# A change to a kernel

A Trainium2 kernel in raw Bass. Each change is traced through the code before it is run; then its result is given, and at the end why.

## The inputs

From the reference program:

~~~python
kernel_name = 'mk_adaln_d2_jaxref_r8_1eb60a'
~~~

The reference program's inputs, by name, type and shape:

~~~text
L0_attn_x: float32 [1, 2048, 128]
L0_attn_Wq: float32 [128, 128]
L0_attn_Wk: float32 [128, 128]
L0_attn_Wv: float32 [128, 128]
L0_attn_Wo: float32 [128, 128]
L0_attn_Wbet: float32 [128, 16]
L0_attn_Wf: float32 [128, 16]
L0_attn_norm_w: float32 [128]
L0_ffn_qw: float32 [128, 128]
L0_ffn_qb: float32 [128]
L0_ffn_kw: float32 [128, 32]
L0_ffn_kb: float32 [32]
L0_ffn_vw: float32 [128, 32]
L0_ffn_vb: float32 [32]
L0_ffn_ow: float32 [128, 128]
L0_ffn_ob: float32 [128]
L0_ffn_gate_w: float32 [128, 8]
L0_ffn_w1: float32 [8, 128, 256]
L0_ffn_w2: float32 [8, 256, 128]
L0_ffn_norm1_w: float32 [128]
L0_ffn_norm2_w: float32 [128]
L0_c: float32 [1, 128]
L0_wmod: float32 [128, 768]
L1_attn_Wq: float32 [8, 128, 128]
L1_attn_bq: float32 [8, 128]
L1_attn_Wk: float32 [8, 128, 128]
L1_attn_bk: float32 [8, 128]
L1_attn_Wv: float32 [8, 128, 128]
L1_attn_bv: float32 [8, 128]
L1_attn_Wo: float32 [8, 128, 128]
L1_attn_bo: float32 [8, 128]
L1_attn_ln1_s: float32 [8, 128]
L1_attn_ln1_b: float32 [8, 128]
L1_attn_Wf1: float32 [8, 128, 512]
L1_attn_bf1: float32 [8, 512]
L1_attn_Wf2: float32 [8, 512, 128]
L1_attn_bf2: float32 [8, 128]
L1_attn_ln2_s: float32 [8, 128]
L1_attn_ln2_b: float32 [8, 128]
L1_ffn_gate_w: float32 [8, 128]
L1_ffn_w1: float32 [8, 128, 352]
L1_ffn_w2: float32 [8, 352, 128]
L1_ffn_w3: float32 [8, 128, 352]
L1_c: float32 [1, 128]
L1_wmod: float32 [128, 768]
~~~

## The kernel

This version passes the check below. Parts that the changes do not touch are left out, as marked.

~~~python
import math
import struct
from contextlib import ExitStack
import concourse.bass as bass
from concourse import mybir
F32 = mybir.dt.float32
BF16 = mybir.dt.bfloat16
I32 = mybir.dt.int32
ALU = mybir.AluOpType
ACT = mybir.ActivationFunctionType
AX = mybir.AxisListType
P = 128
T = 2048
D = 128
NT = T // P
CH = 512
NC = T // CH
TPC = CH // P
H0, HD = 16, 8
NKV, REP = 4, 4
E0, F0 = 8, 256
CAP = int(1.25 * T * 2 / E0)
# ... lines 23 to 26 left out
        self.eng, self.sem, self.n = eng, sem, 0
    def link(self, ins):
        self.n += 1
        ins.then_inc(self.sem, 1)
        self.eng.wait_ge(self.sem, self.n)
# ... lines 32 to 34 left out
def build(nc, A, out):
    ctx = ExitStack()
    with ctx:
        def sb(name, shape, dt=F32, stack=ctx):
            return stack.enter_context(nc.sbuf_tensor(name, shape, dt))
        def sem(name):
            return ctx.enter_context(nc.semaphore(name))
        PS = ctx.enter_context(nc.psum_tensor("PS", [P, 8, CH], F32))
        X = sb("X", [P, NT, D])
        Y = sb("Y", [P, NT, D])
        XN = sb("XN", [P, NT, D])
        H = sb("H", [P, NT, D])
        HT = sb("HT", [P, T])
        ident = sb("ident", [P, P])
        st = sb("st", [P, NT, 6])
        ag = sb("ag", [P, NT, 2])
        vh = sb("vh", [P, NT])
        rs = sb("rs", [P, NT])
        mhalf = sb("mhalf", [P, NT])
        nm1 = sb("nm1", [P, NT])
        nb = sb("nb", [P, NT])
        modr = sb("modr", [P, 2, 6, D])
        modc = sb("modc", [P, 2, 6])
# ... lines 58 to 62 left out
        ch_v, ch_g, ch_a = sem("ch_v"), sem("ch_g"), sem("ch_a")
# ... lines 64 to 70 left out
        def norm_set(tag, **kw):
            s = {n: sem(f"s_{n}{tag}") for n in ("stat", "rstd", "normed", "normg", "turned", "feat", "tok") if n not in kw}
            s.update(kw)
            return s
        SM = norm_set("M")
        S4 = dict(SM, feat=sem("s_feat4"))
        def upto(k, c):
            return NC * k + c + 1
        def tiles(c):
            return range(TPC * c, TPC * c + TPC)
        def ts_(c):
            return slice(TPC * c, TPC * c + TPC)
        def cs(c):
            return slice(CH * c, CH * c + CH)
        def norm_stats(v, chain, S_, src, c, eps, rms):
            for t in tiles(c):
                last = v.bn_stats(st[:, t, :], src[:, t, :])
            chain.link(last)
            for t in tiles(c):
                last = v.bn_aggr(ag[:, t, :], st[:, t, :])
            chain.link(last)
            if rms:
                chain.link(v.tensor_tensor(vh[:, ts_(c)], ag[:, ts_(c), 0], ag[:, ts_(c), 0], ALU.mult))
                chain.link(v.tensor_tensor(vh[:, ts_(c)], vh[:, ts_(c)], ag[:, ts_(c), 1], ALU.add))
                v.tensor_scalar(vh[:, ts_(c)], vh[:, ts_(c)], eps, None, ALU.add).then_inc(S_["stat"], 1)
            else:
                v.tensor_scalar(vh[:, ts_(c)], ag[:, ts_(c), 1], eps, None, ALU.add).then_inc(S_["stat"], 1)
        def norm_rstd(g, chain, S_, k, c, rms):
            g.wait_ge(S_["stat"], upto(k, c))
            a = ts_(c)
            g.tensor_scalar(nm1[:, a], ag[:, a, 0], 0.0 if rms else -1.0, None, ALU.mult)
            chain.link(g.tensor_tensor(rs[:, a], vh[:, a], mhalf[:, a], ALU.pow))
            g.tensor_tensor(nb[:, a], nm1[:, a], rs[:, a], ALU.mult).then_inc(S_["rstd"], 1)
        def norm_pow(g, S_, k, c):
            g.wait_ge(S_["stat"], upto(k, c))
            g.tensor_tensor(rs[:, ts_(c)], vh[:, ts_(c)], mhalf[:, ts_(c)], ALU.pow).then_inc(S_["rstd"], 1)
        def v_norm_apply(v, S_, src, k, c):
            v.wait_ge(S_["rstd"], upto(k, c))
            for t in tiles(c):
                last = v.tensor_scalar(XN[:, t, :], src[:, t, :], ag[:, t, 0:1], rs[:, t:t + 1], ALU.subtract, ALU.mult)
            last.then_inc(S_["normed"], 1)
        def norm_apply(a, S_, src, k, c):
            a.wait_ge(S_["rstd"], upto(k, c))
            for t in tiles(c):
                last = a.activation(XN[:, t, :], src[:, t, :], ACT.Identity, scale=rs[:, t:t + 1],
                                    bias=nb[:, t:t + 1])
            last.then_inc(S_["normed"], 1)
        def norm_turn(pe, S_, k, c, free=None):
            pe.wait_ge(S_["normed"], upto(k, c))
            pe.sem_inc(S_["normg"], 1)
            if free:
                pe.wait_ge(*free)
            for j, t in enumerate(tiles(c)):
                last = pe.transpose(PS[:, 7, P * j:P * j + P], XN[:, t, :], ident[:, :])
            last.then_inc(S_["turned"], 1)
        def norm_feat(a, S_, k, c, scale, bias):
            a.wait_ge(S_["turned"], upto(k, c))
            return a.activation(HT[:, cs(c)], PS[:, 7, :], ACT.Identity, scale=scale, bias=bias).then_inc(S_["feat"], 1)
        def norm_tok(v, chain, S_, k, c, scale, bias):
            v.wait_ge(S_["normg"], upto(k, c))
            a = ts_(c)
            m = v.tensor_tensor(H[:, a, :], XN[:, a, :], scale.unsqueeze(1).to_broadcast([P, TPC, D]), ALU.mult)
            if bias is not None:
                chain.link(m)
                m = v.tensor_tensor(H[:, a, :], H[:, a, :], bias.unsqueeze(1).to_broadcast([P, TPC, D]), ALU.add)
            m.then_inc(S_["tok"], 1)
        norms_w = {n: sb("g_" + n, [P, w]) for n, w in (("n1r", D), ("n1c", 1), ("n2r", D))}
        gw = {n: sb("g_" + n, [P, w]) for n, w in
              (("qw", D), ("kw", NKV * HD), ("vw", NKV * HD), ("ow", D), ("vb", NKV * HD), ("ob", D), ("qb", 1), ("kb", 1))}
        gw.update(norms_w)
        gate0 = sb("gate0", [P, E0])
        gate1 = sb("gate1", [P, E1])
        logit0 = sb("logit0", [P, NT, E0])
        TERMS = ((0, 0), (0, 1), (1, 0), (1, 1), (0, 2), (2, 0), (1, 2))
        SELQ = sb("SELQ", [NKV * HD, 3, 2, P], BF16)
        SELK = sb("SELK", [P, 3, P], BF16)
        kf = sb("kf", [P, HD])
        kones = sb("kones", [P, 3])
        s_gw, s_sel, s_kone = sem("s_gw"), sem("s_sel"), sem("s_kone")
        a0 = ExitStack()
# ... lines 151 to 197 left out
        def hb(ap, x):
            return ap[:, HH * HD * x:HH * HD * (x + 1)].rearrange("p (h i) -> p i h", h=HH).unsqueeze(3).to_broadcast([P, HD, HH, SCOL])
        def sp_pre(sp):
            for c in range(NC):
                sp.dma_start(X[:, ts_(c), :], A["L0_attn_x"][0].rearrange("(p s) d -> p s d", p=P)[:, ts_(c), :]).then_inc(s_xc[c], 16)
# ... lines 203 to 215 left out
        def g_pre(g, chain):
            chain.link(g.memset(ident[:, :], 0.0))
# ... lines 218 to 221 left out
            g.memset(mhalf[:, :], -0.5)
            chain.link(g.memset(eps1[:, :], 1e-6))
            g.affine_select(out=ident[:, :], in_=ident[:, :], compare_op=ALU.not_equal, fill=1.0,
# ... lines 225 to 240 left out
        def pe_turn_x(pe, c):
            pe.wait_ge(SM["normed"], c + 1)
            pe.sem_inc(SM["normg"], 1)
            if c >= 2:
                pe.wait_ge(SM["feat"], c - 1)
            for j, t in enumerate(tiles(c)):
                last = pe.transpose(PS[:, 6 + c % 2, P * j:P * j + P], XN[:, t, :], ident[:, :])
            last.then_inc(SM["turned"], 1)
        def pe_qkv(pe, c):
            pe.wait_ge(s_w0, 7 * 16)
            pe.wait_ge(SM["feat"], c + 1)
            for s in tiles(c):
# ... lines 253 to 255 left out
                pe.matmul(PS[:, s % 4, 0:NQ + D], HT[:, P * s:P * s + P], WC[:, :], start=True, stop=True).then_inc(s_amm, 1)
# ... lines 257 to 268 left out
        def act_feat_x(a, c):
            a.wait_ge(SM["turned"], c + 1)
            a.wait_ge(s_modv, 1)
            a.activation(HT[:, cs(c)], PS[:, 6 + c % 2, :], ACT.Identity, scale=modc[:, 0, 1:2], bias=modc[:, 0, 0:1]).then_inc(SM["feat"], 1)
        def act_qkv(a, tokens):
            for s in tokens:
                a.wait_ge(s_amm, s + 1)
                a.activation(SG[:, s, :], PS[:, s % 4, 0:NQ], ACT.Sigmoid)
                a.activation(V0[:, s, :], PS[:, s % 4, NQ:NQ + D], ACT.Copy).then_inc(s_av, 1)
        def act_a0(a):
            norm_apply(a, SM, X, 0, 0)
            norm_apply(a, SM, X, 0, 1)
# ... lines 281 to 283 left out
            norm_apply(a, SM, X, 0, 2)
# ... lines 285 to 311 left out
        def v_pre(v, chain):
# ... lines 313 to 316 left out
            v.tensor_copy(scb[:, :], scol[:, 0:1].to_broadcast([P, P])).then_inc(s_sc, 1)
# ... lines 318 to 321 left out
            v.tensor_scalar(modc[:, 0, 1:2], COL[:, 0, 1:2], 1.0, None, ALU.add).then_inc(s_modv, 1)
# ... lines 323 to 352 left out
        def v_modcopy(v):
# ... lines 354 to 356 left out
            v.tensor_copy(modc[:, 1, :], COL[:, 1, :]).then_inc(s_modv, 1)
# ... lines 358 to 417 left out
        def act_o(a, s):
            a.wait_ge(s_red, hx(s, 1))
            a.activation(O[:, s, :, :], PS[:, 2 + s % 2, 0:H0 * SCOL], ACT.Copy).then_inc(s_ov, 1)
# ... lines 421 to 432 left out
        def pe_w(pe, s, x):
            pe.wait_ge(s_pr, hx(s, x))
            for i in range(HD):
                pe.matmul(PS[:, x, 0:HH * SCOL], ident[:, :], PR[:, i, heads(x), :].rearrange("p h c -> p (h c)"), start=i == 0, stop=False,
                          skip_group_check=True)
            pe.matmul(PS[:, x, 0:HH * SCOL].rearrange("p (h c) -> p h c", h=HH)[:, :, 0:HD], ident[:, :],
                      V0[:, s, HH * HD * x:HH * HD * (x + 1)].rearrange("p (h c) -> p h c", h=HH),
                      start=False, stop=True, skip_group_check=True).then_inc(s_w, 1)
# ... lines 441 to 489 left out
        def act_rep(a, i):
            a.wait_ge(s_state, hx(NT, 1))
            a.activation(*rep(i), ACT.Copy).then_inc(s_ra, 1)
        def v_rep(v, i):
            v.tensor_copy(*rep(i)).then_inc(s_repv, 1)
        def act_spread(a, k):
            a.wait_ge(s_rt, k + 1)
            a.wait_ge(s_qs, hx(NT - 2, 1))
            a.activation(big[:, CH * k:CH * k + CH], PS[:, 4 + k % 4, :], ACT.Copy).then_inc(s_ra, 1)
        def act_chain(a):
# ... lines 500 to 510 left out
            a.activation(S0t[:, 4:8, :, :].rearrange("p j h c -> p (j h c)"), PS[:, 1, :], ACT.Copy).then_inc(s_ra, 1)
# ... lines 512 to 533 left out
        def pe_corr(pe, s):
# ... lines 535 to 538 left out
            for j in range(HD):
                last = pe.matmul(o, ident[:, :], CP[s % 3][:, j, :, :].rearrange("p h c -> p (h c)"), start=False, stop=j == HD - 1,
                                 skip_group_check=True)
# ... lines 542 to 566 left out
        def act_sq(a, c):
            a.wait_ge(s_cs, TPC * (c + 1))
            a.activation(KN[:, ts_(c), :].rearrange("p t d -> p (t d)"), PS[:, 4 + c, :], ACT.Square).then_inc(s_sq, 1)
# ... lines 570 to 573 left out
        def act_ht(a, c):
            a.wait_ge(s_ot, c + 1)
            a.activation(HT[:, cs(c)], PS[:, c % 2, :], ACT.Copy).then_inc(s_otc, 1)
# ... lines 577 to 601 left out
        def v_scale(v, chain, c):
# ... lines 603 to 605 left out
            v.tensor_tensor(Y[:, ts_(c), :].rearrange("p s (h c) -> p (s h) c", h=H0),
                            PS[:, 4 + c, :].rearrange("p (g c) -> p g c", c=HD),
                            kn2[:, g].unsqueeze(2).to_broadcast([P, TPC * H0, HD]), ALU.mult).then_inc(s_on, 1)
# ... lines 609 to 695 left out
        def sp_gqa(sp):
            f = "L0_ffn_"
            for n in ("qw", "kw", "vw", "ow"):
                sp.dma_start(gw[n][:, :], A[f + n]).then_inc(s_gw, 16)
            for n, w in (("vb", "vb"), ("ob", "ob"), ("n1r", "norm1_w"), ("n2r", "norm2_w")):
                sp.dma_start(gw[n][:, :], A[f + w].partition_broadcast(P)).then_inc(s_gw, 16)
            sp.dma_start(gw["qb"][:, :], A[f + "qb"].rearrange("(p a) -> p a", a=1)).then_inc(s_gw, 16)
            for c in range(NC):
                sp.dma_start(gw["kb"][32 * c:32 * c + 32, :], A[f + "kb"].rearrange("(p a) -> p a", a=1)).then_inc(s_gw, 16)
            sp.dma_start(gate0[:, :], A["L0_ffn_gate_w"]).then_inc(R0["s_in"], 16)
            sp.dma_start(gw["n1c"][:, :], A[f + "norm1_w"].rearrange("(p a) -> p a", a=1)).then_inc(s_gw, 16)
# ... lines 707 to 717 left out
        def sp_stacks(sp):
            sp.wait_ge(s_ksp, 3)
            for n in range(3):
                for c in range(NC):
                    sp.dma_start(scr_k[n][:, cs(c)], KP[32 * c:32 * c + 32, n, :]).then_inc(s_scr, 16)
# ... lines 723 to 758 left out
        def g_gqa_pre(g, chain):
            chain.link(g.memset(VS[:, :, :, :], 0.0))
            g.tensor_copy(identb[:, :], ident[:, :]).then_inc(s_const2, 1)
# ... lines 762 to 767 left out
            for c in (2, 3):
                x = yq[:, cs(c)]
                g.wait_ge(s_qsp, QS_AT[c] + 1)
                g.tensor_tensor(x, x, QP[:, 0, cs(c)], ALU.subtract).then_inc(s_qsp, 1)
                g.wait_ge(s_qsp, QS_AT[c] + 3)
                g.tensor_tensor(QP[:, 2, cs(c)], x, QP[:, 1, cs(c)], ALU.subtract).then_inc(s_qsp, 1)
        ONES2 = float(struct.unpack("<f", struct.pack("<I", 0x3F803F80))[0])
        def pe_turn_q(pe, c):
            pe.wait_ge(SM["normed"], upto(1, c))
            pe.sem_inc(SM["normg"], 1)
            if c >= 2:
                pe.wait_ge(SM["feat"], upto(1, c - 2))
# ... lines 780 to 785 left out
        def pe_proj_q(pe, c):
            if c >= 2:
                pe.wait_ge(s_q32, c - 1)
            pe.matmul(PS[:, c % 2, :], gw["qw"][:, :], HT[:, cs(c)], start=True, stop=True).then_inc(s_b0q, 1)
# ... lines 790 to 793 left out
        def pe_qkv_g(pe, c):
            pe.wait_ge(SM["feat"], upto(1, c))
# ... lines 796 to 814 left out
        def act_stack(a, n):
            what, c, jj = STK[n]
            a.wait_ge(s_stk, n + 1)
            if what == "q":
                a.activation(QST[:, jj, cs(c)], PS[:, 2 + n % 2, :], ACT.Identity, bias=zero1[:, 0:1]).then_inc(s_stkc, 1)
            else:
                a.activation(KST[:, 0, cs(c)], PS[:, 2 + n % 2, :], ACT.Identity, bias=kones[:, 0:1]).then_inc(s_stkc, 1)
        def pe_gqa_pre(pe):
# ... lines 823 to 830 left out
            pe.wait_ge(SM["feat"], upto(1, 2))
            pe_proj_k(pe, 2)
            pe_proj_v(pe, 2)
            pe.wait_ge(SM["feat"], upto(1, 3))
# ... lines 835 to 843 left out
        def act_q32(a, c):
            a.wait_ge(s_b0q, c + 1)
            a.activation(yq[:, cs(c)], PS[:, c % 2, :], ACT.Identity, bias=gw["qb"][:, 0:1]).then_inc(s_q32, 1)
        def act_gqa_pre(a):
# ... lines 848 to 850 left out
            for c in range(NC):
                a.wait_ge(SM["turned"], upto(1, c))
                a.activation(HT[:, cs(c)], PS[:, 7 - 2 * (c % 2), :], ACT.Identity, scale=modc[:, 0, 4:5],
                             bias=modc[:, 0, 3:4]).then_inc(SM["feat"], 1)
# ... lines 855 to 859 left out
            a.activation(PV[:, :], PS[:, 4, :], ACT.Identity, bias=gw["kb"][:, 0:1]).then_inc(s_k32, 1)
# ... lines 861 to 876 left out
        def act_split_q(a, c):
# ... lines 878 to 880 left out
            a.activation(QP[:, 0, cs(c)], x, ACT.Copy).then_inc(s_qsp, 1)
            a.wait_ge(s_qsp, QS_AT[c] + 2)
            a.activation(QP[:, 1, cs(c)], x, ACT.Copy).then_inc(s_qsp, 1)
# ... lines 884 to 907 left out
        def pe_job(pe, job):
# ... lines 909 to 939 left out
            elif what == "turn_n":
                pe.wait_ge(SM["normed"], upto(2, u))
                pe.sem_inc(SM["normg"], 1)
# ... lines 943 to 946 left out
            elif what == "logits":
                pe.wait_ge(R0["s_in"], 16)
                pe.wait_ge(SM["feat"], upto(2, u))
# ... lines 950 to 956 left out
        def v_job(v, chain, job):
# ... lines 958 to 960 left out
            if what == "max":
# ... lines 962 to 967 left out
                else:
                    chain.link(r)
                    v.sem_inc(s_mfree, 1)
                    v.tensor_reduce(MM[:, :], MX[:, :, :, :, :].rearrange("p x j t k -> p (x j t) k"), AX.X, ALU.max).then_inc(s_mm, 1)
# ... lines 972 to 977 left out
            elif what == "turn_ao":
                if u == 0:
                    v.wait_ge(SM["tok"], NC)
                v.tensor_copy(AT[:, cs(u)], PS[:, b, :]).then_inc(s_atc, 1)
                v.wait_ge(s_atc, u + 1)
                v.sem_inc(s_mfree, 1)
            elif what == "ow":
# ... lines 985 to 991 left out
                if u != 0:
                    for c in ((0, 1) if u == 1 else (u,)):
                        v.wait_ge(SM["rstd"], upto(2, c))
                        v.tensor_tensor(XN[:, ts_(c), :], Y[:, ts_(c), :], rs[:, ts_(c)].unsqueeze(2).to_broadcast([P, TPC, D]),
                                        ALU.mult).then_inc(SM["normed"], 1)
            elif what == "turn_n":
                v.tensor_scalar(HT[:, cs(u)], PS[:, b, :], gw["n1c"][:, 0:1], None, ALU.mult).then_inc(SM["feat"], 1)
                v.wait_ge(SM["feat"], upto(2, u))
# ... lines 1000 to 1003 left out
            else:
# ... lines 1005 to 1008 left out
                v.tensor_tensor(ao, b7[:, :, :, 0:HD], RD[:, :, :].unsqueeze(3).to_broadcast([P, TPC, REP, HD]), ALU.mult).then_inc(s_ao, 1)
# ... lines 1010 to 1021 left out
        def sp_gqa_rows(sp):
            for u in range(NU):
                g, qc = u // NC, u % NC
                sp.wait_ge(s_nmp, u + 1)
                for a in range(3):
                    for x in range(2):
                        for jj in range(2):
                            at = 2 * 2 * TPC * a + 2 * TPC * x + TPC * jj
                            sp.dma_start(QST[64 * x + SK + a:64 * x + SK + a + 1, 2 * g + jj, cs(qc)].rearrange("r (t p) -> r t p", p=P),
# ... lines 1031 to 1033 left out
        def pe_values(pe, u, kt, half):
# ... lines 1035 to 1039 left out
            for j in range(REP):
                last = pe.matmul(PS[32 * j:32 * j + 32, 3, h], VS[:, kt, u // NC, :], PB[:, kt % 2, j, h],
                                 start=(kt == 0 and half == 0), stop=(kt == NT - 1 and half == 1),
                                 tile_position=(0, 32 * j), skip_group_check=True)
            if half:
                last.then_inc(s_pv, 1)
        def pe_gqa(pe):
            pe.wait_ge(s_vs, 1)
            for n, job in enumerate(first_jobs):
# ... lines 1049 to 1055 left out
            for u in range(NU):
                g, qc = u // NC, u % NC
                pe.wait_ge(s_row[u % 2], ROWS * (u // 2 + 1))
                for i in range(UM):
# ... lines 1060 to 1063 left out
                    for x in range(2):
                        r = slice(64 * x, 64 * x + SR)
                        pe.matmul(PS[:, (at + x) % 3, :], KST[r, g, P * kt:P * kt + P], QST[r, 2 * g + jj, cs(qc)],
# ... lines 1067 to 1078 left out
        AT = XN[:, :, :].rearrange("p s d -> p (s d)")
        def act_values(a, u):
# ... lines 1081 to 1083 left out
            a.activation(PV[:, :], PS[:, 3, :], ACT.Copy).then_inc(s_pvc, 1)
        def act_gqa(a):
            for u in range(NU):
                for kt in range(NT):
# ... lines 1088 to 1091 left out
                    for j in range(REP):
                        at = UI * u + REP * kt + j
                        a.wait_ge(s_qk, at + 1)
                        a.activation(PB[:, kt % 2, j, :], PS[:, at % 3, :], ACT.Exp, scale=HD ** -0.5).then_inc(s_exp, 1)
# ... lines 1096 to 1115 left out
        def bc(ap):
            return ap.unsqueeze(2).to_broadcast([P, NT, 8])
# ... lines 1118 to 1120 left out
        def v_top2(v, chain, r):
            L, t, m, k = r["L"], r["t"], r["m"], r["k"]
            for n, one in enumerate(("one", "two")):
# ... lines 1124 to 1128 left out
                chain.link(v.tensor_reduce(m[:, :], src[:, :, :], AX.X, ALU.max))
                chain.link(v.tensor_tensor(t[:, :, :], src[:, :, :], bc(m[:, :]), ALU.is_equal))
                chain.link(v.tensor_tensor(t[:, :, :], t[:, :, :], rank8[:, :].unsqueeze(1).to_broadcast([P, NT, 8]), ALU.mult))
                chain.link(v.tensor_reduce(k[:, :], t[:, :, :], AX.X, ALU.max))
                chain.link(v.tensor_tensor(r[one][:, :, :], t[:, :, :], bc(k[:, :]), ALU.is_equal))
        def pe_weights(pe, r):
            pe.wait_ge(r["s_w"], r["nth"])
            pe.transpose(PS[:, 5, 0:P], r["wt"][:, :, :].rearrange("p s e -> p (s e)"), ident[:, :]).then_inc(r["s_tr"], 1)
# ... lines 1137 to 1145 left out
        def weight_row(r, e):
            return r["scr"].rearrange("s e p -> e s p")[e].partition_broadcast(P)
        c0 = ExitStack()
        R0 = router("0", c0, E0, 1)
        W1 = sb("W1", [P, 2, F0], F32, c0)
        W2 = sb("W2", [P, 2, F0 // P, D], F32, c0)
        SB = sb("SB", [P, 2, NT, P], F32, c0)
# ... lines 1153 to 1159 stand in the diff
        s_h, s_g, s_hid, s_hfree = sem("s_h"), sem("s_g"), sem("s_hid"), sem("s_hfree")
        s_oc, s_ott, s_y = sem("s_oc"), sem("s_ott"), sem("s_y")
        M0 = F0 // P
        IT = NC * M0
        def g_rank(g, chain):
            for e in range(8):
                chain.link(g.memset(rank8[:, e:e + 1], float(8 - e)))
            chain.link(g.memset(below[:, :], 1.0))
            g.affine_select(out=below[:, :], in_=below[:, :], compare_op=ALU.is_ge, fill=0.0, base=-1,
                            pattern=[[1, P]], channel_multiplier=-1).then_inc(s_rk, 1)
# ... lines 1170 to 1172 left out
        def v_route0(v, chain, r):
            v.sem_inc(r["s_l"], 1)
            v.wait_ge(s_rk, 1)
# ... lines 1176 to 1187 left out
            chain.link(v.tensor_tensor(a[:, :, :], a[:, :, :], PS[:, 6, 0:8].unsqueeze(1).to_broadcast([P, NT, 8]), ALU.add))
# ... lines 1189 to 1191 left out
            chain.link(v.tensor_reduce(m[:, :], b[:, :, :], AX.X, ALU.add))
# ... lines 1193 to 1197 left out
        def pe_route0(pe, r):
            pe.wait_ge(r["s_cnt"], 1)
            pe.matmul(PS[:, 6, 0:8], below[:, :], r["two"][:, 0, :], start=True, stop=True).then_inc(r["s_cntd"], 1)
            for _ in range(3):
                pe.matmul(PS[:, 7, :], ident[:, :], HT[:, cs(0)], start=True, stop=True)
            pe_weights(pe, r)
        def sp_expert0(sp, e, k):
            sp.dma_start(W1[:, k, :], A["L0_ffn_w1"].rearrange("e d f -> d e f")[:, e, :] if isinstance(e, int)
                         else A["L0_ffn_w1"].rearrange("e d f -> d e f")[:, bass.ds(e, 1), :].rearrange("d e f -> d (e f)")).then_inc(s_ew[k], 16)
            w2 = A["L0_ffn_w2"].rearrange("e (m f) d -> f e m d", f=P)
            sp.dma_start(W2[:, k, :, :], w2[:, e, :, :] if isinstance(e, int)
                         else w2[:, bass.ds(e, 1), :, :].rearrange("f e m d -> f (e m) d")).then_inc(s_ew[k], 16)
# ... lines 1210 to 1213 left out
        def sp_moe0(sp, r):
# ... lines 1215 to 1218 left out
            with sp.Fori(0, E0 // 2 - 1) as i:
                for k in range(2):
                    sp.wait_ge(s_ewfree, k + 2)
                    sp_expert0(sp, i * 2 + (k + 2), k)
                    sp.wait_ge(s_sbfree, k + 1)
                    sp_row(sp, r, i * 2 + (k + 2), k)
                sp.sem_inc(s_ewfree, -2)
                sp.sem_inc(s_sbfree, -2)
        def pe_sums0(pe):
            for c in range(NC):
                pe.matmul(PS[:, c, :], ident[:, :], HT[:, cs(c)], start=True, stop=False, skip_group_check=True)
            pe.sem_inc(s_hfree, 4)
        def pe_row(pe, r):
            pe.wait_ge(r["s_pd"], r["nth"])
            for c in range(NC):
                for j, t in enumerate(tiles(c)):
                    last = pe.matmul(PS[:, 4 + c, P * j:P * j + P], ident[:, E0 * t:E0 * t + 1].to_broadcast([P, P]), r["wtT"][:, :],
# ... lines 1236 to 1238 left out
            return (NC + 1) * (r["nth"] - 1) + 1 + c + 1
        def act_row(a, r, B, c):
            a.wait_ge(r["s_tr"], row_at(r, c))
            a.activation(B[:, 0, ts_(c), :].rearrange("p t n -> p (t n)"), PS[:, 4 + c, :], ACT.Copy).then_inc(s_sb0[0], 4)
        def v_row(v, r, B, c):
            v.wait_ge(r["s_tr"], row_at(r, c))
# ... lines 1245 to 1279 stand in the diff
                    k, c = i // IT, i % IT // M0
                    if i % IT == 0:
                        v.wait_ge(s_sb0[k], 16)
                    v.wait_ge(s_g, i + 1)
                    v.tensor_tensor(HID[:, i % 4, :], HID[:, i % 4, :], SB[:, k, ts_(c), :].rearrange("p t n -> p (t n)"),
                                    ALU.mult).then_inc(s_hid, 1)
# ... lines 1286 to 1298 stand in the diff
        c0.close()
        d0 = ExitStack()
        G2B = sb("G2B", [P, CH], F32, d0)
        Y1, Y2 = sb("Y1", [P, CH], F32, d0), sb("Y2", [P, CH], F32, d0)
        N1, N2 = sb("N1", [P, TPC, D], F32, d0), sb("N2", [P, TPC, D], F32, d0)
        BS = sb("BS", [P, 2, TPC, 6], F32, d0)
# ... lines 1305 to 1310 left out
        Q1 = sb("Q1", [P, T], F32, d0)
# ... lines 1312 to 1318 left out
        s_k, s_v, s_q = sem("s_k"), sem("s_v"), sem("s_q")
        s_kr, s_ks, s_qe = sem("s_kr"), sem("s_ks"), sem("s_qe")
# ... lines 1321 to 1333 left out
        def sp_block(sp, b):
            k = b % 2
            for j, w in enumerate(("Wk", "Wv", "Wq", "Wo")):
# ... lines 1337 to 1339 left out
            for j, w in enumerate(COLS):
# ... lines 1341 to 1352 left out
        def pe_in(pe, b, j, c, bank, done, *free):
            pe.wait_ge(*((s_bx2, NC * (b - 1) + c + 1) if b else (S4["feat"], c + 1)))
            for f in free:
                pe.wait_ge(*f)
            pe.matmul(PS[:, bank, :], WA[:, b % 2, j, :], HT[:, cs(c)], start=True, stop=True).then_inc(done, 1)
# ... lines 1358 to 1364 left out
        def pe_wo(pe, b, c):
            pe.wait_ge(s_vv, NC * b + c + 1)
            pe.matmul(PS[:, OBANK[c], :], WO2[:, :], Q1[:, cs(c)], start=True, stop=True).then_inc(s_wo, 1)
        def pe_turn(pe, bank, src, done):
            for j in range(TPC):
                x = pe.transpose(PS[:, bank, P * j:P * j + P], src[:, P * j:P * j + P], ident[:, :])
# ... lines 1371 to 1451 left out
        def pe_out1(pe, c):
# ... lines 1453 to 1455 left out
            for j in range(TPC):
                x = pe.transpose(PS[:, c % 3, P * j:P * j + P], HT[:, CH * c + P * j:CH * c + P * j + P], ident[:, :])
            x.then_inc(s_bxt, 1)
        def pe_turn1(pe, c):
            pe.wait_ge(SM["normed"], upto(5, c))
            if c >= 2:
                pe.wait_ge(SM["feat"], upto(5, c - 2))
            for j, t in enumerate(tiles(c)):
                x = pe.transpose(PS[:, 3 + c % 2, P * j:P * j + P], XN[:, t, :], ident[:, :])
            x.then_inc(SM["turned"], 1)
        def pe_logits1(pe, c):
            pe.wait_ge(R1["s_in"], 16 + 16 * E1)
            pe.wait_ge(SM["feat"], upto(5, c))
            for t in tiles(c):
                x = pe.matmul(PS[:, 5, E1 * t:E1 * t + E1], HT[:, P * t:P * t + P], gate1[:, :], start=True, stop=True)
            if c == NC - 1:
# ... lines 1472 to 1484 stand in the diff
            pe_v(pe, b, 2, (s_qe, n + 2))
            pe_v(pe, b, 3)
            for _ in range(WARM):
# ... lines 1488 to 1493 stand in the diff
            for b in range(NB):
                pe_body(pe, b)
        KGROUPS = (slice(0, 1), slice(1, 3), slice(3, 4))
        def act_k(a, b, g):
            c = KGROUPS[g]
            n = c.stop - c.start
# ... lines 1500 to 1503 left out
        def act_qe(a, b, c):
            a.wait_ge(s_q, NC * b + c + 1)
            return a.activation(Q1[:, cs(c)], PS[:, QBANK[c], :], ACT.Exp, bias=col(b, BQ))
# ... lines 1507 to 1509 left out
        def act_x2(a, b, c):
            n = NC * b + c
            a.wait_ge(s_u2, n + 1)
            if b == NB - 1:
                a.wait_ge(s_ga, 1)
            a.activation(HT[:, cs(c)], PS[:, 7, :], ACT.Identity, scale=col(b, C2), bias=col(b, B2)).then_inc(s_bx2, 1)
        def act_inputs(a, chain, b):
# ... lines 1517 to 1531 stand in the diff
            a.preload_act_table_set("natural_log")
            a.wait_ge(s_ks, b + 1)
            for h in range(2):
                a.wait_ge(s_p, n + 2 * h + 2)
                c = slice(2 * CH * h, 2 * CH * h + 2 * CH)
# ... lines 1537 to 1542 stand in the diff
            a.wait_ge(s_wo, NC * b + c + 1)
            a.wait_ge(s_bo, b + 1)
            a.activation(ZR[:, c, :], PS[:, OBANK[c], :], ACT.Gelu_apprx_tanh, bias=GB[:, 0:1]).then_inc(s_g1, 1)
        def act_x1(a, b, c):
            n = NC * b + c
            a.wait_ge(s_u1, n + 1)
            if n >= 2:
                a.wait_ge(s_y2, n - 1)
            a.activation(X1[:, n % 2, :], PS[:, 2, :], ACT.Identity, scale=col(b, C1), bias=col(b, B1)).then_inc(s_bx1, 1)
# ... lines 1552 to 1590 left out
        def act_feat1(a, c):
            a.wait_ge(SM["turned"], upto(5, c))
            a.activation(HT[:, cs(c)], PS[:, 3 + c % 2, :], ACT.Identity, scale=modc[:, 1, 4:5], bias=modc[:, 1, 3:4]).then_inc(SM["feat"], 1)
        def v_k(v, chain, b, g):
            c = KGROUPS[g]
            v.wait_ge(s_kr, NC * b + c.stop)
            chain.link(v.scalar_tensor_tensor(out=RK[:, c, :], in0=EK[:, c, :], scalar=1.0, in1=RK[:, c, :],
                                              op0=ALU.min, op1=ALU.add, accum_out=acc[:, 1, g:g + 1]))
        def v_kv(v, b, g):
            c = KGROUPS[g]
            v.wait_ge(s_v, NC * b + c.stop)
            return v.scalar_tensor_tensor(out=EK[:, c, :], in0=PS[:, VBANK[c.start]:VBANK[c.start] + c.stop - c.start, :],
                                          scalar=col(b, BV), in1=RK[:, c, :],
                                          op0=ALU.add, op1=ALU.mult, accum_out=acc[:, 0, g:g + 1])
        def v_p(v, chain, b, c):
            v.wait_ge(s_qe, NC * b + c + 1)
            chain.link(v.tensor_scalar(Q1[:, cs(c)], Q1[:, cs(c)], -1.0, 1.0, ALU.add, ALU.add))
            v.scalar_tensor_tensor(out=Q1[:, cs(c)], in0=ZR[:, c, :], scalar=1.0, in1=Q1[:, cs(c)],
                                   op0=ALU.add, op1=ALU.min).then_inc(s_p, 1)
        def v_inputs(v, chain, b):
# ... lines 1611 to 1621 left out
            v.tensor_reduce(KS[:, 1:2], acc[:, 1, :], AX.X, ALU.add).then_inc(s_ks, 1)
# ... lines 1623 to 1632 left out
            chain.link(v.tensor_reduce(KS[:, 0:1], acc[:, 0, :], AX.X, ALU.add))
# ... lines 1634 to 1637 left out
        def v_y1(v, b, c):
# ... lines 1639 to 1642 left out
            v.tensor_tensor(Y1[:, :], ZR[:, c, :], HT[:, cs(c)], ALU.add).then_inc(s_y1, 1)
# ... lines 1644 to 1652 left out
        def v_apply(v, side, bank, N, rstd, used, done, n):
            v.wait_ge(rstd, n + 1)
# ... lines 1655 to 1662 left out
        def v_body(v, chain, b):
# ... lines 1664 to 1668 left out
            for m in range(NC):
# ... lines 1670 to 1679 left out
                if b == NB - 1 and m == NC - 1:
# ... lines 1681 to 1683 left out
                    v_norm_apply(v, SM, X, 5, 0)
# ... lines 1685 to 1688 left out
        def v_blocks(v, chain):
            v_inputs(v, chain, 0)
            for b in range(NB):
                if b == NB - 1:
                    v.wait_ge(s_lw[b % 2], LW * (b // 2 + 1))
                    v.tensor_scalar(CL[:, b % 2, C2:B2 + 1], CL[:, b % 2, C2:B2 + 1], modc[:, 1, 2:3], None, ALU.mult).then_inc(s_ga, 1)
# ... lines 1695 to 1714 left out
        def g_blocks(g):
            def g1(n):
                g.wait_ge(s_ep1, n + 1)
                g.tensor_tensor(RR[:, 0, :], VE[:, 0, :], mhalf[:, 0:TPC], ALU.pow).then_inc(s_r1, 1)
            def g2(n):
                g.wait_ge(s_ep2, n + 1)
                g.tensor_tensor(RR[:, 1, :], VE[:, 1, :], mhalf[:, 0:TPC], ALU.pow).then_inc(s_r2, 1)
# ... lines 1722 to 1747 left out
        OT1 = sb("OT1", [P, T], F32, e0)
# ... lines 1749 to 1754 left out
        def v_route1(v, chain, r):
            v_logits(v, chain, r)
            chain.link(v.tensor_reduce(r["m"][:, :], r["L"][:, :, :], AX.X, ALU.max))
# ... lines 1758 to 1762 left out
            chain.link(v.tensor_reduce(r["m"][:, :], r["p"][:, :, :], AX.X, ALU.add))
# ... lines 1764 to 1770 left out
        def sp_expert1(sp, e, k):
# ... lines 1772 to 1775 left out
            sp.dma_start(G1[:, k, :], of("w1")).then_inc(s_ew[k], 16)
            sp.dma_start(G3[:, k, :], of("w3")).then_inc(s_ew[k], 16)
            sp.dma_start(G2[:, k, 0:full // P, :], w2[0:full].rearrange("(m f) d -> f m d", f=P)).then_inc(s_ew[k], 16)
            sp.dma_start(G2[0:F1 - full, k, M1 - 1, :], w2[full:F1]).then_inc(s_ew[k], 16)
# ... lines 1780 to 1782 left out
        def sp_moe1(sp):
# ... lines 1784 to 1787 left out
            with sp.Fori(0, E1 // 2 - 1) as i:
# ... lines 1789 to 1795 left out
        def g_moe1(g, chain):
            with g.Fori(0, E1 // 2):
                n = chain.n
                for k in range(2):
                    g.wait_ge(s_sb0[k], 16)
                    for c in range(NC):
                        i = NC * k + c
                        g.wait_ge(s_xsfree, i + 1)
                        chain.link(g.tensor_tensor(XS[:, c % 2, :], HT[:, cs(c)],
                                                   SB1[:, k, ts_(c), :].rearrange("p t n -> p (t n)"), ALU.mult))
# ... lines 1806 to 1811 left out
        def pe_sums1(pe):
            pe.wait_ge(s_zero, 1)
            for c in range(NC):
                pe.matmul(PS[:, c, :], ident[:, :], zero[:, :], start=True, stop=False, skip_group_check=True)
            pe.sem_inc(s_xsfree, 2)
        def pe_moe1(pe):
            pe.wait_ge(s_sb0[0], 4 * NC)
            with pe.Fori(0, E1 // 2):
                for i in range(2 * IT1 + 2):
                    if i < 2 * IT1:
                        k, c, (f, w) = i // IT1, i % IT1 // M1, HTILES[i % M1]
                        if i % IT1 == 0:
                            pe.wait_ge(s_ew[k], EW1)
                        if i % M1 == 0:
                            pe.wait_ge(s_xs, i // M1 + 1)
                        if i >= 2:
                            pe.wait_ge(s_hid, i - 1)
                        b = 4 + 2 * (i % 2)
                        pe.matmul(PS[0:w, b, :], G1[:, k, f:f + w], XS[:, c % 2, :], start=True, stop=True).then_inc(s_h, 1)
                        last = pe.matmul(PS[0:w, b + 1, :], G3[:, k, f:f + w], XS[:, c % 2, :], start=True, stop=True)
                        last.then_inc(s_z3, 1)
                    if i >= 2:
# ... lines 1834 to 1836 left out
                        pe.wait_ge(s_hid, o + 1)
                        if m == M1 - 1:
                            pe.sem_inc(s_xsfree, 1)
                        pe.matmul(PS[:, c, :], G2[0:w, k, m, :], HG[0:w, o % 4, :], start=False, stop=False,
                                  skip_group_check=True).then_inc(s_hfree, 1)
                for s in s_ew:
                    pe.sem_inc(s, -EW1)
                pe.sem_inc(s_xs, -2 * NC)
                pe.sem_inc(s_hid, -2 * IT1)
        def act_moe1(a):
            with a.Fori(0, E1 // 2):
                for i in range(2 * IT1):
                    w = HTILES[i % M1][1]
                    a.wait_ge(s_h, i + 1)
                    a.wait_ge(s_hfree, i + 1)
                    if i in (3, IT1 + 3):
                        a.sem_inc(s_gwfree, 1)
                    a.activation(HG[0:w, i % 4, :], PS[0:w, 4 + 2 * (i % 2), :], ACT.Silu).then_inc(s_g, 1)
                a.sem_inc(s_h, -2 * IT1)
                a.sem_inc(s_hfree, -2 * IT1)
        def v_moe1(v):
            with v.Fori(0, E1 // 2):
                for i in range(2 * IT1):
                    w = HTILES[i % M1][1]
                    v.wait_ge(s_g, i + 1)
                    v.wait_ge(s_z3, i + 1)
                    v.tensor_tensor(HG[0:w, i % 4, :], HG[0:w, i % 4, :], PS[0:w, 5 + 2 * (i % 2), :], ALU.mult).then_inc(s_hid, 1)
                v.sem_inc(s_g, -2 * IT1)
                v.sem_inc(s_z3, -2 * IT1)
        def v_last(v):
            for c in range(NC):
                v.wait_ge(s_ott, NC + c + 1)
                v.tensor_tensor(X[:, ts_(c), :], X[:, ts_(c), :], PS[:, 4 + c, :].rearrange("p (t d) -> p t d", t=TPC),
                                ALU.add).then_inc(s_y, 1)
# ... lines 1871 to 1873 left out
        def _(sp):
# ... lines 1875 to 1877 left out
            sp_gqa_rows(sp)
            for b in range(2):
                sp_block(sp, b)
            sp.wait_ge(s_src, NC)
            sp_moe0(sp, R0)
            sp_blocks(sp)
# ... lines 1884 to 1890 stand in the diff
        def _(g):
            chain = Chain(g, ch_g)
            g_pre(g, chain)
            for c in range(NC):
                norm_rstd(g, chain, SM, 0, c, False)
            g_zero(g, chain)
# ... lines 1897 to 1899 left out
            for c in range(NC):
                norm_rstd(g, chain, SM, 1, c, False)
            g.wait_ge(SM["rstd"], 2 * NC)
            g.wait_ge(s_x1, NC)
            g_gqa_pre(g, chain)
            for c in range(NC):
                norm_tok(g, chain, SM, 1, c, modr[:, 0, 4, :], modr[:, 0, 3, :])
            g.wait_ge(s_const2, 1)
            g_rank(g, chain)
            g_neg(g, chain)
# ... lines 1910 to 1918 stand in the diff
            g.wait_ge(SM["feat"], 6 * NC)
            g_moe1(g, chain)
        @block.scalar
        def _(a):
            act_pre(a)
            act_a0(a)
            act_out(a)
            a.wait_ge(s_mod, 1)
            act_gqa_pre(a)
            act_gqa(a)
            act_route0(a, R0)
# ... lines 1930 to 1947 stand in the diff
            pe_chain(pe)
            pe.wait_ge(s_mod, 1)
            pe_out(pe)
            pe_gqa_pre(pe)
            pe_gqa(pe)
            pe_sums0(pe)
# ... lines 1954 to 1972 stand in the diff
            v_pre(v, chain)
            v_kones(v, chain)
            v_a0(v, chain)
            v_chain(v, chain)
            v.wait_ge(s_mod, 1)
            v_out(v, chain)
            v_gqa_pre(v, chain)
            v_gqa(v, chain)
# ... lines 1981 to 2001 stand in the diff
                v_row(v, R1, SB1, c)
            v_moe1(v)
            v_last(v)
NAMES = [
    "L0_attn_x", "L0_attn_Wq", "L0_attn_Wk", "L0_attn_Wv", "L0_attn_Wo", "L0_attn_Wbet", "L0_attn_Wf", "L0_attn_norm_w",
    "L0_ffn_qw", "L0_ffn_qb", "L0_ffn_kw", "L0_ffn_kb", "L0_ffn_vw", "L0_ffn_vb", "L0_ffn_ow", "L0_ffn_ob",
# ... lines 2008 to 2026 left out
~~~

## The check

Each version is built for the chip and then run in the instruction-level simulator with its race detector on. The run must end, and the outputs must be finite and agree with the reference within bounds. A version can fail by a data race, a semaphore race, a deadlock, NaN or inf, wrong values, a read of memory that it has not written, or a refusal by the build. The simulator fills memory that was never written with NaN and refuses most reads of bytes that still belong to an earlier tile.

## Change 1, to the kernel above

~~~diff
--- before.py
+++ after.py
@@ -1153,7 +1153,7 @@
         HID = sb("HID", [P, 4, CH], F32, c0)
         OT = sb("OT", [P, T], F32, c0)
         n2g = sb("n2g", [P, D], F32, c0)
-        s_rk, s_x2 = sem("s_rk"), sem("s_x2")
+        s_rk, s_sq3, s_rs3, s_x2 = sem("s_rk"), sem("s_sq3"), sem("s_rs3"), sem("s_x2")
         s_ewfree, s_sbfree = sem("s_ewfree"), sem("s_sbfree")
         s_ew = [sem(f"s_ew{k}") for k in range(2)]
         s_sb0 = [sem(f"s_sb{k}") for k in range(2)]
@@ -1245,35 +1245,86 @@
             v.tensor_copy(B[:, 0, ts_(c), :].rearrange("p t n -> p (t n)"), PS[:, 4 + c, :]).then_inc(s_sb0[0], 4)
         def pe_moe0(pe):
             pe.wait_ge(s_sb0[0], 4 * NC)
-            with pe.Fori(0, E0 // 2):
-                for i in range(2 * IT + 3):
-                    if i < 2 * IT:
-                        k, c, m = i // IT, i % IT // M0, i % M0
-                        if i % IT == 0:
-                            pe.wait_ge(s_ew[k], 32)
-                        if i >= 4:
-                            pe.wait_ge(s_hid, i - 3)
-                        pe.matmul(PS[:, 4 + i % 4, :], W1[:, k, P * m:P * m + P], HT[:, cs(c)], start=True, stop=True).then_inc(s_h, 1)
-                    if i >= 3:
-                        o = i - 3
-                        k, c, m = o // IT, o % IT // M0, o % M0
-                        pe.wait_ge(s_hid, o + 1)
-                        if o % IT == IT - 1:
-                            pe.sem_inc(s_sbfree, 1)
-                        pe.matmul(PS[:, c, :], W2[:, k, m, :], HID[:, o % 4, :], start=False, stop=False, skip_group_check=True).then_inc(s_hfree, 1)
-                for s in s_ew:
-                    pe.sem_inc(s, -32)
-                pe.sem_inc(s_hid, -2 * IT)
+            with pe.Fori(0, E0 // 2 - 1):
+                pe_pair0(pe, {})
+            pe_pair0(pe, {IT + 5: 0, IT + 7: 1, 2 * IT + 1: 2, 2 * IT + 2: 3})
+        def pe_pair0(pe, out_at):
+            for i in range(2 * IT + 3):
+                if i < 2 * IT:
+                    k, c, m = i // IT, i % IT // M0, i % M0
+                    if i % IT == 0:
+                        pe.wait_ge(s_ew[k], 32)
+                    if i >= 4:
+                        pe.wait_ge(s_hid, i - 3)
+                    pe.matmul(PS[:, 4 + i % 4, :], W1[:, k, P * m:P * m + P], HT[:, cs(c)], start=True, stop=True).then_inc(s_h, 1)
+                if i >= 3:
+                    o = i - 3
+                    k, c, m = o // IT, o % IT // M0, o % M0
+                    pe.wait_ge(s_hid, o + 1)
+                    if o % IT == IT - 1:
+                        pe.sem_inc(s_sbfree, 1)
+                    pe.matmul(PS[:, c, :], W2[:, k, m, :], HID[:, o % 4, :], start=False, stop=False, skip_group_check=True).then_inc(s_hfree, 1)
+                if i in out_at:
+                    pe_back0(pe, out_at[i])
+            for s in s_ew:
+                pe.sem_inc(s, -32)
+            pe.sem_inc(s_hid, -2 * IT)
+        BACK0 = (0, 1, 2, 6)
+        def pe_back0(pe, c):
+            pe.wait_ge(s_oc, c + 1)
+            for j, t in enumerate(tiles(c)):
+                last = pe.transpose(PS[:, BACK0[c], P * j:P * j + P], OT[:, P * t:P * t + P], ident[:, :])
+            last.then_inc(s_ott, 1)
         def act_moe0(a):
-            with a.Fori(0, E0 // 2):
+            with a.Fori(0, E0 // 2 - 1):
                 for i in range(2 * IT):
-                    a.wait_ge(s_h, i + 1)
-                    a.wait_ge(s_hfree, i + 1)
-                    if i in (3, IT + 3):
-                        a.sem_inc(s_ewfree, 1)
-                    a.activation(HID[:, i % 4, :], PS[:, 4 + i % 4, :], ACT.Gelu).then_inc(s_g, 1)
+                    act_gelu0(a, i)
                 a.sem_inc(s_h, -2 * IT)
                 a.sem_inc(s_hfree, -2 * IT)
+            for i in range(2 * IT):
+                act_gelu0(a, i)
+                if i == IT + 4:
+                    act_sum0(a, 0)
+                if i == IT + 6:
+                    act_sum0(a, 1)
+            act_sq0(a, 0)
+            act_sum0(a, 2)
+            act_sq0(a, 1)
+            act_sum0(a, 3)
+            act_sq0(a, 2)
+            act_sq0(a, 3)
+            a.sem_inc(s_h, -2 * IT)
+            a.sem_inc(s_hfree, -2 * IT)
+        def act_gelu0(a, i):
+            a.wait_ge(s_h, i + 1)
+            a.wait_ge(s_hfree, i + 1)
+            if i in (3, IT + 3):
+                a.sem_inc(s_ewfree, 1)
+            a.activation(HID[:, i % 4, :], PS[:, 4 + i % 4, :], ACT.Gelu).then_inc(s_g, 1)
+        def act_sum0(a, c):
+            a.wait_ge(s_hfree, 4 + IT + M0 * (c + 1))
+            a.activation(OT[:, cs(c)], PS[:, c, :], ACT.Copy).then_inc(s_oc, 1)
+        def act_sq0(a, c):
+            a.wait_ge(s_ott, c + 1)
+            for j, t in enumerate(tiles(c)):
+                last = a.activation(OT[:, P * t:P * t + P], PS[:, BACK0[c], P * j:P * j + P], ACT.Square, accum_out=vh[:, t:t + 1])
+            last.then_inc(s_sq3, 1)
+        def v_moe0_out(v, chain):
+            def x2(c):
+                v.wait_ge(s_rs3, c + 1)
+                for j, t in enumerate(tiles(c)):
+                    last = v.scalar_tensor_tensor(out=XN[:, t, :], in0=PS[:, BACK0[c], P * j:P * j + P], scalar=rs[:, t:t + 1], in1=n2g[:, :],
+                                                  op0=ALU.mult, op1=ALU.mult)
+                chain.link(last)
+                chain.link(v.tensor_tensor(X[:, ts_(c), :], X[:, ts_(c), :], XN[:, ts_(c), :], ALU.add))
+                norm_stats(v, chain, S4, X, c, 1e-5, False)
+            v.sem_inc(SM["stat"], NC)
+            v.sem_inc(SM["normed"], NC)
+            x2(0)
+            for c in range(1, NC):
+                x2(c)
+                v_norm_apply(v, S4, X, 4, c - 1)
+            v_norm_apply(v, S4, X, 4, NC - 1)
         def v_moe0(v):
             with v.Fori(0, E0 // 2):
                 for i in range(2 * IT):
@@ -1286,13 +1337,13 @@
                 for s in s_sb0:
                     v.sem_inc(s, -16)
                 v.sem_inc(s_g, -2 * IT)
-        def pe_back(pe, n, OT):
+        def pe_back(pe, OT):
             for c in range(NC):
-                pe.wait_ge(s_oc, NC * n + c + 1)
+                pe.wait_ge(s_oc, NC + c + 1)
                 for j, t in enumerate(tiles(c)):
                     last = pe.transpose(PS[:, 4 + c, P * j:P * j + P], OT[:, P * t:P * t + P], ident[:, :])
                 last.then_inc(s_ott, 1)
-        def act_back(a, n, OT, hfree, scale):
+        def act_back(a, OT, hfree, scale):
             a.wait_ge(hfree, 4)
             for c in range(NC):
                 a.activation(OT[:, cs(c)], PS[:, c, :], ACT.Identity, scale=scale).then_inc(s_oc, 1)
@@ -1472,13 +1523,19 @@
                 x.then_inc(R1["s_mm"], 1)
         def pe_inputs(pe, b):
             n = NC * b
+            if b == 0:
+                norm_turn(pe, S4, 4, 1, (S4["feat"], 1))
             pe_q(pe, b, 1)
             pe_k(pe, b, 1)
+            if b == 0:
+                norm_turn(pe, S4, 4, 2, (S4["feat"], 2))
             pe_k(pe, b, 2)
             pe_v(pe, b, 0, *([(s_g2, n)] if b else []))
             pe_q(pe, b, 2, (s_qe, n + 1))
             if b:
                 pe_u2(pe, n - 1)
+            if b == 0:
+                norm_turn(pe, S4, 4, 3, (S4["feat"], 3))
             pe_v(pe, b, 1, (s_kr, n + 1))
             pe_k(pe, b, 3, (s_kr, n + 3))
             pe_q(pe, b, 3, (s_kr, n + 3))
@@ -1488,6 +1545,7 @@
                 pe.matmul(PS[:, 7, :], WA[:, b % 2, 0, :], HT[:, cs(0)], start=True, stop=True)
         def pe_blocks(pe):
             pe.wait_ge(s_lw[0], LW)
+            norm_turn(pe, S4, 4, 0)
             pe_q(pe, 0, 0)
             pe_k(pe, 0, 0)
             pe_inputs(pe, 0)
@@ -1517,15 +1575,22 @@
             n = NC * b
             a.preload_act_table_set("exp_and_others")
             if b == 0:
+                act_feat4(a, 0)
                 act_qr(a, b, 0)
             act_qe(a, b, 0).then_inc(s_qe, 1)
             act_k(a, b, 0)
+            if b == 0:
+                act_feat4(a, 1)
             act_qe(a, b, 1)
             act_qr(a, b, 1).then_inc(s_qe, 1)
+            if b == 0:
+                act_feat4(a, 2)
             act_k(a, b, 1)
             if b:
                 act_x2(a, b - 1, NC - 1)
             act_qe(a, b, 2)
+            if b == 0:
+                act_feat4(a, 3)
             act_k(a, b, 2)
             act_qr(a, b, 2).then_inc(s_qe, 1)
             act_qe(a, b, 3).then_inc(s_qe, 1)
@@ -1537,6 +1602,8 @@
                 last = a.activation(Q1[:, c], Q1[:, c], ACT.Ln, scale=KS[:, 1:2], bias=tiny1[:, 0:1])
             chain.link(last)
             a.preload_act_table_set("gelu_apprx_tanh_and_others")
+        def act_feat4(a, c):
+            norm_feat(a, S4, 4, c, modc[:, 1, 1:2], modc[:, 1, 0:1])
         def act_v(a, b, c):
             a.activation(Q1[:, cs(c)], Q1[:, cs(c)], ACT.Tanh, scale=0.5, bias=lnz1[:, 0:1]).then_inc(s_vv, 1)
         def act_g1(a, b, c):
@@ -1884,7 +1951,7 @@
             sp.wait_ge(s_x3, NC)
             sp_moe1(sp)
             for c in range(NC):
-                sp.wait_ge(s_y, NC + c + 1)
+                sp.wait_ge(s_y, c + 1)
                 sp.dma_start(out[0].rearrange("(p s) d -> p s d", p=P)[:, ts_(c), :], X[:, ts_(c), :]).then_inc(s_done, 16)
             sp.wait_ge(s_done, 16 * NC)
         @block.gpsimd
@@ -1910,9 +1977,15 @@
             for c in range(NC):
                 norm_rstd(g, chain, SM, 2, c, True)
             for c in range(NC):
-                norm_rstd(g, chain, SM, 3, c, True)
-            for c in range(NC):
-                norm_rstd(g, chain, S4, 4, c, False)
+                g.wait_ge(s_sq3, c + 1)
+                if c == 0:
+                    g.sem_inc(SM["rstd"], NC)
+                a = ts_(c)
+                chain.link(g.tensor_scalar(vh[:, a], vh[:, a], 1.0 / D, 1e-6, ALU.mult, ALU.add))
+                g.tensor_tensor(rs[:, a], vh[:, a], mhalf[:, a], ALU.pow).then_inc(s_rs3, 1)
+                if c:
+                    norm_pow(g, S4, 4, c - 1)
+            norm_pow(g, S4, 4, NC - 1)
             g_blocks(g)
             g.wait_ge(s_x3, NC)
             g.memset(zero[:, :], 0.0).then_inc(s_zero, 1)
@@ -1930,18 +2003,12 @@
             for c in (0, 2):
                 act_row(a, R0, SB, c)
             act_moe0(a)
-            act_back(a, 0, OT, s_hfree, 1.0)
-            for c in range(NC):
-                norm_apply(a, SM, Y, 3, c)
-            for c in range(NC):
-                norm_apply(a, S4, X, 4, c)
-                norm_feat(a, S4, 4, c, modc[:, 1, 1:2], modc[:, 1, 0:1])
             act_blocks(a, Chain(a, ch_a))
             act_route1(a, R1)
             for c in (0, 2):
                 act_row(a, R1, SB1, c)
             act_moe1(a)
-            act_back(a, 1, OT1, s_hfree, modc[:, 1, 5:6])
+            act_back(a, OT1, s_hfree, modc[:, 1, 5:6])
         @block.tensor
         def _(pe):
             pe_a0(pe)
@@ -1954,19 +2021,14 @@
             pe_route0(pe, R0)
             pe_row(pe, R0)
             pe_moe0(pe)
-            pe_back(pe, 0, OT)
-            pe.wait_ge(SM["normed"], 4 * NC)
-            pe.sem_inc(SM["normg"], NC)
             pe.sem_inc(SM["turned"], NC)
-            for c in range(NC):
-                norm_turn(pe, S4, 4, c, (S4["feat"], c) if c else (s_y, NC))
             pe.sem_inc(SM["feat"], 2 * NC)
             pe_blocks(pe)
             pe_sums1(pe)
             pe_weights(pe, R1)
             pe_row(pe, R1)
             pe_moe1(pe)
-            pe_back(pe, 1, OT1)
+            pe_back(pe, OT1)
         @block.vector
         def _(v):
             chain = Chain(v, ch_v)
@@ -1981,21 +2043,9 @@
             v_route0(v, chain, R0)
             for c in (1, 3):
                 v_row(v, R0, SB, c)
+            chain.link(v.tensor_tensor(n2g[:, :], modr[:, 0, 5, :], gw["n2r"][:, :], ALU.mult))
             v_moe0(v)
-            v.tensor_tensor(n2g[:, :], modr[:, 0, 5, :], gw["n2r"][:, :], ALU.mult)
-            for c in range(NC):
-                v.wait_ge(s_ott, c + 1)
-                chain.link(v.tensor_copy(Y[:, ts_(c), :], PS[:, 4 + c, :].rearrange("p (t d) -> p t d", t=TPC)))
-                v.sem_inc(s_y, 1)
-            for c in range(NC):
-                norm_stats(v, chain, SM, Y, c, 1e-6, True)
-            for c in range(NC):
-                v.wait_ge(SM["normed"], 3 * NC + c + 1)
-                chain.link(v.tensor_tensor(XN[:, ts_(c), :], XN[:, ts_(c), :], n2g[:, :].unsqueeze(1).to_broadcast([P, TPC, D]), ALU.mult))
-                v.tensor_tensor(X[:, ts_(c), :], X[:, ts_(c), :], XN[:, ts_(c), :], ALU.add).then_inc(s_x2, 1)
-            v.wait_ge(s_x2, NC)
-            for c in range(NC):
-                norm_stats(v, chain, S4, X, c, 1e-5, False)
+            v_moe0_out(v, chain)
             v_blocks(v, chain)
             v_route1(v, chain, R1)
             for c in (1, 3):
~~~

### Trace

1. Hunks in order.
 - `s_sq3`, `s_rs3` are added; `s_x2` stays declared.
 - `pe_moe0` runs 3 looped trips plus one straight pair with `pe_back0` at i = 13, 15, 17, 18 into banks 0, 1, 2, 6.
 - `act_moe0` is split likewise; `act_sum0` copies banks 0..3 to OT, and `act_sq0` squares into OT and accumulates in vh.
 - `v_moe0_out` is new (XN, X, st, ag, vh; `stat`, `normed`).
 - `pe_back`/`act_back` lose n.
 - `pe_inputs`, `pe_blocks` and the ACT inputs take in the kind-4 turns (bank 7) and features (HT).
 - SP waits `s_y` at c+1. Pool does the rstd work with `norm_pow`.
 - The old ACT, PE and Vector blocks go, and `n2g` is computed before `v_moe0`.

2. Sizes: M0 = 2, IT = 8, so a pair has 16 hidden tiles and PE runs i = 0..18. `s_hfree` starts at 4 from `pe_sums0`, gains 16 per pair and loses 16 on ACT. `act_sum0` waits 12 + 2(c+1) = 14, 16, 18, 20. Chunk 0 of the second expert ends with o = 9, the tenth output, hence 14; chunk 3 ends with o = 15, hence 20. The sums are complete when copied.

3. Can the peeled pair deadlock? At i = 12 PE issues the first matmul and o = 9, which needs `s_hid` 10 and so gelu 9. ACT passes gelu 12, then sum 0. PE at i = 13 issues h 13 and o = 10, then waits `s_oc` 1, which is available. ACT gelu 13 already has its h. Gelu 14 needs h 14, issued at i = 14 after back 0; sum 1 needs o = 11 at i = 14. Back 1 at i = 15 follows h 15, so gelu 15 can run. `act_sq0(0)` needs `s_ott` 1; sum 2 needs o = 13 at i = 16; back 2 at i = 17 needs `s_oc` 3. Sq 1 needs `s_ott` 2; sum 3 needs o = 15 at i = 18, issued before back 3. Every wait has an earlier producer.

4. Bank 6 at back 3: its last hidden tile is i = 14. PE has waited `s_hid` 16 and `s_oc` 4, both behind gelu 14's read. Banks 0, 1, 2 are overwritten only after `s_oc` says their copy completed. The first-matmul flag clears bits only in those finished banks. OT is overwritten by Square only after `s_ott`, behind the PE reads. These orders are real completions.

5. Counts. `stat` is 12 after kinds 0..2; `v.sem_inc(SM["stat"], NC)` makes 16 and x2(0) makes 17 = `upto(4, 0)`. `normed` is 12, +4, then 17..20 from `v_norm_apply`. `rstd`: +4 after `s_sq3` 1, then 17..20. The Pool waits and Vector waits of kind 2 lie before the MoE, so the bare increments meet no pending wait. `turned` still takes NC before the first turn. `normg` loses one NC; the printed users of `norm_tok` are kind 1 and `pe_turn1` does not touch it. `s_oc` and `s_ott` are 4 at the end, so the second use at NC + c + 1 fits. `s_y` is now only from `v_last`, and SP waits c + 1.

6. Pool/Vector cycle: Pool c = 0 gives `s_rs3` 1; Vector x2(0) gives stat 17, then waits `s_rs3` 2. Pool c = 1 gives that before `norm_pow(..., 0)`. Vector then waits rstd 17. At the end Pool's last `norm_pow` waits stat 20, from x2(3). No circle.

7. Data in that chain: vh chunk c is written by ACT, scaled by Pool with a link, read by `pow`, then `s_rs3`. Vector rewrites vh chunk c only after `wait_ge(s_rs3, c + 1)`. rs chunk c is read by x2(c), which is linked before stat, and only then rewritten by `norm_pow`. XN chunk c is scratch, linked, then overwritten one chunk later. Sum of squares / 128 + 1e-6 to the power -0.5 is the old RMS factor (mean² + variance); `(x - mean) * rs` equals the old apply.

8. Operands: `scalar_tensor_tensor` takes one PSUM tensor, one SBUF tensor and a [P,1] scalar, so the Trainium skill's PSUM page (at most one PSUM tensor input for VectorE) is kept. Pool touches vh, rs and mhalf only, all SBUF. Square with `accum_out` reads PSUM on ACT and is legal.

9. Interleaving of kind 4: PE order is turn 0, q0, k0, turn 1, q1, k1, turn 2, k2, v0, q2, turn 3, v1, k3, q3. ACT order is f0, qr0, qe0, k group 0, f1, qe1, qr1, f2, k group 1, qe2, f3, k group 2. f2 needs turn 2, which needs f1; k group 1 needs k1, k2, and k2 needs f2. qe2 needs q2, issued before turn 3; f3 needs turn 3, which needs f2. v1 needs `s_kr` 1 and k3 needs 3, both from ACT groups 0 and 1. No circle. Bank 7 is guarded by the `S4["feat"]` waits, and turn 0 by `s_hid` 16.

10. PSUM overlap: normed 17 follows x2(1), so q0 and k0 can run beside x2(2), x2(3), which read banks 2 and 6. normed 18 follows x2(2), so q1 and k1 can run beside x2(3) on bank 6. The tables QBANK and that of k are left out. Using 6 rather than 3 for the last chunk fits banks 3..5 being needed by those early products, but no printed line closes it.

11. SBUF overlap: `c0.close()` precedes d0, so d0 tensors may share the bytes of `n2g`. Vector reads `n2g` in x2(2) and x2(3) while ACT may write Q1 and the other q/k outputs for chunk 0, and chunk 1 of q. n2g lies behind 36,864 bytes of W1, W2, SB, HID and OT plus the router. Where d0's tensors other than the printed ones fall is left out; a hit is possible, not shown. OT, HID and SB have no reader left then.

12. `n2g` written earlier: `chain.link` orders it before use. The arrival of `gw["n2r"]` was needed by Vector before too, and only MoE waits, none of them on `s_gw`, lay between the two places. The c0 bytes are already written by `v_row` just before. The removed `s_x2` increments leave only their own printed wait, also removed; an unseen wait would hang.

13. Weighing: counts, cycles and values close. The riskiest accesses are x2(2) and x2(3) reading banks 2, 6 and `n2g` beside the first block work; `v_norm_apply(v, S4, X, 4, c - 1)` after x2(c) holds most of it back, with the rest hidden in unseen bank and address tables. The forecast is a pass, with a data race as the main alternative.

Verdict before the run: it passes the check (chance of passing: 64 in 100).

### Result

The version failed with a data race.

~~~text
RaceCondition: Single-core race (core 0)
WRITE(Q1) without proper synchronization with prior op READ(n2g) which is DVE instruction #1346, but this WRITE is only synchronized with DVE instructions through #1324.
Prior Instruction I-16963 : DVE TensorScalarPtr out=[dt.float32@XN_set+1920:[[2048, 128], [1, 128]]] in=[dt.float32@PS_set+3456:[[4096, 128], [1, 128]], dt.float32@rs_set+15:[[16, 128], [1, 1]], dt.float32@n2g_set:[[128, 128], [1, 128]]] op0=AluOpType.mult reverse0=False op1=AluOpType.mult reverse1=False apply_transpose=False is_tensor_scalar_addr=False is_scalar_tensor_tensor=True is_tensor_tensor_scan=False negate_second_output=False  update:S[ch_v]++1
Current Instruction I-4401 : ACT Activation wait:S[s_q]>=1 out=[dt.float32@Q1_set:[[2048, 128], [1, 512]]] in=[dt.float32@PS_set:[[4096, 128], [1, 512]], dt.float32@CL_set:[[26, 128], [1, 1]], 1, 0] func=ActivationFunctionType.Exp  update:S[s_qe]++1
~~~

## Trying a fix

Step 11 names this overlap: ACT I-4401 writes Q1 chunk 0 while x2(3)'s DVE #1346 reads `n2g`; the write is ordered only through #1324. The product needs bytes outside `c0`; computing it in place in `gw["n2r"]` supplies them without another allocation.

~~~diff
--- before.py
+++ after.py
@@ -1153,5 +1153,5 @@
         HID = sb("HID", [P, 4, CH], F32, c0)
         OT = sb("OT", [P, T], F32, c0)
-        n2g = sb("n2g", [P, D], F32, c0)
+        n2g = gw["n2r"]
         s_rk, s_sq3, s_rs3, s_x2 = sem("s_rk"), sem("s_sq3"), sem("s_rs3"), sem("s_x2")
         s_ewfree, s_sbfree = sem("s_ewfree"), sem("s_sbfree")
~~~

`g_n2r` belongs to the outer stack, so no `d0` tensor can take its bytes, and the multiply reads and writes the same elements in place before the linked x2 reads. No space is added. A left-out later reader of the original weight would get wrong values, and a conflict on bank 2 or 6, whose users are partly unseen, may now show. A pass remains more likely. Chance of passing: 72 in 100.

The patched version passed the check.

The run confirms that moving the product out of the `c0` bytes removes the reported race; the patched version was not run on a chip. It cures the fault and adds no wait, so the overlap with the first block work stays. It gives up the unscaled `norm2_w` row in `gw["n2r"]`, for which no later printed reader remains. A separate default-stack tensor beside `gate0` would keep that row if there is room for it.

## Why change 1 failed

A tensor's bytes may pass to a later stack only when its last access is ordered before the new tensor's first write. Before the change, all `n2g` products came before `v.wait_ge(s_x2, NC)` and the first kind-4 statistics, so `normed` 17 covered them. The Trainium skill's architecture overview calls unsynchronised concurrent access to the same memory a real hazard, so on a chip the product could multiply by Exp results; this was not run.

The trace in hindsight. Step 11 reached the right pair and let it go: "a hit is possible, not shown". It treated the exact address of `Q1` as the deciding fact. The printed code already showed the lifetime risk: `n2g` lives on `c0`, `c0.close()` stands before `d0`, and its reads now run beside the first block work. That needed a finding, with the shared bytes as the likely part.

Step 13 is false where it says that `v_norm_apply(v, S4, X, 4, c - 1)` after `x2(c)` "holds most of it back". With c = 1 it releases chunk 0 after only two of the four `x2` calls. Following `normed` 17 through turn 0, `act_feat4(a, 0)` and `pe_q(pe, 0, 0)` to `s_q` 1 gives an Exp ordered behind neither `x2(2)` nor `x2(3)`.

Step 10's suspicion about banks 2 and 6 concerns code that the patched version keeps. The check reported no race there; that settles nothing about the chip.

To carry over. When a change lets work of the next phase start before the last reads of the previous one, list each tensor on the closed stack that is still read or written, and check that the new phase's first write to any bytes it may share is ordered after its last access.
